# A change to a kernel

A Trainium2 kernel in raw Bass. Each change is traced through the code before it is run; then its result is given, and at the end why.

## The inputs

The reference program's inputs, by name, type and shape:

~~~text
x: float32 [16, 112, 112, 96]
L0_conv_qkv_w: float32 [96, 288]
L0_conv_qkv_b: float32 [288]
L0_conv_proj_w: float32 [96, 96]
L0_conv_proj_b: float32 [96]
L0_conv_rel_bias: float32 [169, 3]
L0_conv_ln1_g: float32 [96]
L0_conv_ln1_b: float32 [96]
L0_conv_ln2_g: float32 [96]
L0_conv_ln2_b: float32 [96]
L0_conv_fc1_w: float32 [96, 384]
L0_conv_fc1_b: float32 [384]
L0_conv_fc2_w: float32 [384, 96]
L0_conv_fc2_b: float32 [96]
L1_conv_dw_kernel: float32 [3, 3, 1, 96]
L1_conv_dw_bias: float32 [96]
L1_conv_pw_kernel: float32 [1, 1, 96, 96]
L1_conv_pw_bias: float32 [96]
L1_conv_gamma: float32 [96]
L1_conv_beta: float32 [96]
L1_conv_moving_mean: float32 [96]
L1_conv_moving_var: float32 [96]
~~~

## The kernel

This version passes the check below. Parts that the changes do not touch are left out, as marked.

~~~python
from contextlib import ExitStack
import numpy as np
import concourse.bass as bass
from concourse import mybir
ALU = mybir.AluOpType
ACT = mybir.ActivationFunctionType
F32 = mybir.dt.float32
AX_X = mybir.AxisListType.X
WS, SHIFT = 7, 3
NT = WS * WS
HW, C, HEADS = 112, 96, 3
HD = C // HEADS
NWIN = HW // WS
TOK = WS * HW
PT_ = WS * NWIN
HALF = TOK // 2
HID = 4 * C
MC = HID // 128
PAIRS = NWIN // 2
GROUPS = [(0, 3), (3, 3), (6, 2)]
HEAD_ORDER = ((0, 1, 2), (2, 0, 1))
HALVES = ((0, 4), (4, 3))
SCALE = float(HD) ** -0.5
LN_EPS, BN_EPS = 1e-4, 1e-3
MASKED = -100.0
MAP_W = HW + 2
AREA = 10
AREAS = 5
TOP_ROWS, LOW_ROWS = 5, 2
LOOP_FIRST = 5
UNROLL = 4
def swin_conv_kernel(nc, x, qkv_w, qkv_b, proj_w, proj_b, rel_bias_rt, ln1_g, ln1_b, ln2_g, ln2_b,
                     fc1_w, fc1_b, fc2_w, fc2_b, dw_kernel, dw_bias, pw_kernel, pw_bias, gamma, beta,
                     moving_mean, moving_var, eye, rolled_eye, mask, head_blocks, out):
    B = x.shape[0]
    NS = B * NWIN
    LOOPS = (NS - 2 - LOOP_FIRST) // UNROLL
    x_chunks = x.rearrange("b h (c j) f -> (b h c) (j f)", j=WS)
    out_rows = out.rearrange("b h w f -> (b h) w f")
    def nth(strip, tiles, tile):
        if isinstance(strip, int) and strip > NS - 1:
            return tiles * NS
        return tiles * strip + tile + 1
    def wait(eng, sem, count):
        if isinstance(count, int) and count <= 0:
            return
        eng.wait_ge(sem, count)
    def has(strip):
        return not isinstance(strip, int) or 0 <= strip < NS
    def start(value, most):
        if isinstance(value, int):
            return value
        return nc.s_assert_within(value, 0, most,
                                  skip_runtime_bounds_check_because="it follows from the strip's number")
    def steps(eng, step, first=-2):
        for t in range(first, LOOP_FIRST):
            step(t, t % UNROLL)
        with eng.Fori(0, LOOPS) as it:
            for u in range(UNROLL):
                step(it * UNROLL + (LOOP_FIRST + u), (LOOP_FIRST + u) % UNROLL)
        for t in range(LOOP_FIRST + UNROLL * LOOPS, NS + 3):
            step(t, t % UNROLL)
    def is_zero(value, period):
        return 1 - (value + period - 1) // period
    def area_of_strip(s):
        k = s % NWIN
        own = k % 2 + (k + 1) // NWIN + is_zero(s % (2 * NWIN), 2 * NWIN) * 3 \
            + is_zero((s + NWIN) % (2 * NWIN), 2 * NWIN) * 4
        return own * AREA
# ... lines 70 to 74 left out
    with ExitStack() as ctx:
        def sb(name, *shape):
            return ctx.enter_context(nc.sbuf_tensor(name, list(shape), F32))
        def sem(name):
            return ctx.enter_context(nc.semaphore(name))
# ... lines 80 to 90 left out
        bqkv = sb("bqkv", C, 3)
        bfc1 = sb("bfc1", 128, MC)
        minus_half = sb("minus_half", 128, WS)
        x_in = sb("x_in", PT_, 4, WS, C)
        xn = sb("xn", PT_, WS, C)
        x1 = sb("x1", PT_, WS, C)
        x1n = sb("x1n", PT_, WS, C)
        o_tile = sb("o_tile", HW, 2, WS, C)
        xT = sb("xT", C, NWIN, 2, 64)
        qT = sb("qT", C, TOK + 16)
        kbd = sb("kbd", C, HEADS + 1, TOK)
        prob = sb("prob", 128, PAIRS * HEADS, 64)
        vbd = sb("vbd", 128, 2, NWIN * C + HD)
        probT = sb("probT", 128, 4, 3, 128)
# ... lines 105 to 109 left out
        smax = sb("smax", 128, PAIRS * HEADS)
        ssum = sb("ssum", 128, PAIRS * HEADS)
        srec = sb("srec", 128, PAIRS * HEADS)
        ln = [{name: sb(f"{name}{i}", PT_, *shape) for name, shape in
               (("stats", (WS, 6)), ("sum", (WS,)), ("diff", (WS,)), ("dev", (WS,)), ("between", (WS,)),
                ("within", (WS,)), ("minus_mean", (WS,)), ("var_eps", (WS,)), ("rstd", (WS,)))} for i in (1, 2)]
        bank = [ctx.enter_context(nc.psum_tensor(f"bank{i}", [128, 512], F32)) for i in range(8)]
        const_loaded, rows_loaded = sem("const_loaded"), sem("rows_loaded")
        bias_loaded, bias_doubled, row_moved = sem("bias_loaded"), sem("bias_doubled"), sem("row_moved")
        pool_cleared, dve_set, pe_set, pool_set = sem("pool_cleared"), sem("dve_set"), sem("pe_set"), sem("pool_set")
        x_loaded = [sem(f"x_loaded{i}") for i in range(4)]
        out_stored = [sem(f"out_stored{i}") for i in range(2)]
        xt_psum, q_psum, k_psum, v_psum = sem("xt_psum"), sem("q_psum"), sem("k_psum"), sem("v_psum")
        s_psum, pt_psum, o_psum, proj_psum = sem("s_psum"), sem("pt_psum"), sem("o_psum"), sem("proj_psum")
        x1t_psum, h_psum, y_psum, yt_psum = sem("x1t_psum"), sem("h_psum"), sem("y_psum"), sem("yt_psum")
        pw_psum = sem("pw_psum")
        xt_ready, q_ready, k_ready, exp_done = sem("xt_ready"), sem("q_ready"), sem("k_ready"), sem("exp_done")
        pt_ready, o_ready, x1t_ready = sem("pt_ready"), sem("o_ready"), sem("x1t_ready")
        h_ready, ymap_ready = sem("h_ready"), sem("ymap_ready")
        s_biased, max_ready, sum_done, rec_ready = sem("s_biased"), sem("max_ready"), sem("sum_done"), sem("rec_ready")
        v_ready, y_ready, x1_ready, out_ready = sem("v_ready"), sem("y_ready"), sem("x1_ready"), sem("out_ready")
        stats_done = [sem("stats1_done"), sem("stats2_done")]
        parts_done = [sem("parts1_done"), sem("parts2_done")]
        halves_done = [sem("halves1_done"), sem("halves2_done")]
        ln_ready = [sem("ln1_ready"), sem("ln2_ready")]
        top_done, low_done = sem("top_done"), sem("low_done")
        shifted, p_ready = sem("shifted"), sem("p_ready")
        rstd_done = [sem("rstd1_done"), sem("rstd2_done")]
        xn_ready, x1n_ready = sem("xn_ready"), sem("x1n_ready")
        bias0 = hT[:, 0, 0:HEADS * NT]
        maskt = hT[:, 1, 0:4 * NT].rearrange("p (a b m) -> p a b m", a=2, b=2)
        pw_raw = hT[0:C, 2, 0:C]
# ... lines 142 to 148 left out
        inv_row, var_eps, row_a, row_b, pw_row, std_row, mh_row = (scratch[:, i * C:(i + 1) * C] for i in range(7))
        block = ctx.enter_context(nc.Block())
        @block.sync
        def _(sp):
# ... lines 153 to 167 left out
            def load(t, phase):
                s = t + 3
                if not has(s):
                    return
                slot = (phase + 3) % UNROLL
                wait(sp, x1_ready, nth(t - 1, 2, 1))
                image, k = s // NWIN, s % NWIN
                first = (image * HW + k * WS + SHIFT) * NWIN
                wrapped = (image * HW + (k + 1) % NWIN * WS) * NWIN
                top = (WS - SHIFT) * NWIN
                dst = x_in[:, slot].rearrange("p j f -> p (j f)")
                sp.dma_start(dst[0:top], x_chunks[bass.ds(start(first, B * HW * NWIN - top), top)]).then_inc(x_loaded[slot], 16)
                sp.dma_start(dst[top:PT_], x_chunks[bass.ds(start(wrapped, B * HW * NWIN - (PT_ - top)), PT_ - top)]).then_inc(x_loaded[slot], 16)
            def store(t, phase):
                i = t - 3
                if not has(i):
                    return
                slot = phase % 2
                wait(sp, out_ready, nth(i, 2, 1))
                image, k = i // NWIN, (i + 1) % NWIN
                top = image * HW + k * WS + 2
                low = image * HW + (k + 1) % NWIN * WS
                for row, at, n in ((top, 0, TOP_ROWS), (low, TOP_ROWS, LOW_ROWS)):
                    sp.dma_start(out_rows[bass.ds(start(row, B * HW - n), n)].rearrange("r w f -> w r f"),
                                 o_tile[:, slot, at:at + n]).then_inc(out_stored[slot], 16)
            def step(t, phase):
                load(t, phase)
                store(t, phase)
            sp.wait_ge(pool_cleared, 1)
            side = 2 * WS - 1
            for jx in range(WS):
                for ry in range(WS):
                    n = jx * WS + ry
                    src = rel_bias_rt[:, WS - 1 - jx:side - jx, WS - 1 - ry:side - ry]
                    sp.dma_start(bias0[n:n + 1], src).then_inc(bias_loaded, 16)
            load(-3, 1)
            load(-2, 2)
            sp.wait_ge(bias_loaded, 16 * NT)
            sp.dma_start(bias0[64:64 + NT], bias0[0:NT]).then_inc(bias_doubled, 16)
            sp.wait_ge(dve_set, 6)
            sp.dma_start(wproj[C:C + 1], proj_row).then_inc(row_moved, 16)
            sp.wait_ge(dve_set, 12)
            sp.dma_start(wpw[C:C + 1], pw_row).then_inc(row_moved, 16)
            steps(sp, step, first=-1)
            stores = [(NS + 1) // 2, NS // 2]
            sp.wait_ge(out_stored[1], 32 * stores[0])
            sp.wait_ge(out_stored[0], 32 * stores[1])
        @block.tensor
        def _(pe):
# ... lines 217 to 228 left out
            pe.wait_ge(row_moved, 32)
            pe.wait_ge(pool_cleared, 2)
            def scores(t):
                if not has(t):
                    return
                wait(pe, q_ready, nth(t, 2, 1))
                wait(pe, k_ready, nth(t, 2, 1))
                for g, (first, n) in enumerate(GROUPS):
                    if g == 0:
                        wait(pe, xt_ready, nth(t + 1, 2, 1))
                    elif g == 1:
                        wait(pe, out_ready, nth(t - 4, 2, 0))
                    else:
                        wait(pe, ymap_ready, nth(t - 2, 2, 1))
                    for p in range(n):
                        for side in range(2):
                            w = 2 * (first + p) + side
                            mm = pe.matmul(bank[g][64 * side:64 * side + 64, p * HEADS * NT:(p + 1) * HEADS * NT],
                                           qT[:, w * NT:w * NT + 64],
                                           kbd[:, 1 - (first + p) % 2:4 - (first + p) % 2, w * NT:(w + 1) * NT],
                                           start=True, stop=True)
                    mm.then_inc(s_psum, 1)
            def queries_keys(t):
                if not has(t + 1):
                    return
                wait(pe, xt_ready, nth(t + 1, 2, 1))
                for u in range(2):
                    if u == 0:
                        wait(pe, out_ready, nth(t - 4, 2, 1))
                    else:
                        wait(pe, ymap_ready, nth(t - 2, 2, 0))
                    pe.matmul(bank[3 + u][0:C, 0:HALF], wqkv[:, 0:C], xT[:, 8 * u:8 * u + 8, 0, 0:NT],
                              start=True, stop=True).then_inc(q_psum, 1)
                for u in range(2):
                    if u == 0:
                        wait(pe, x1_ready, nth(t - 1, 2, 0))
                    else:
                        wait(pe, o_ready, nth(t - 1, 2, 1))
                    pe.matmul(bank[5 + u][0:C, 0:HALF], wqkv[:, C:2 * C], xT[:, 8 * u:8 * u + 8, 0, 0:NT],
                              start=True, stop=True).then_inc(k_psum, 1)
            def values(t, tiles):
                if not has(t + 1):
                    return
                for i in tiles:
                    if i < 2:
                        wait(pe, s_biased, nth(t, 3, i + 1))
                    else:
                        wait(pe, q_ready, nth(t + 1, 2, i - 2))
                    for j in range(4):
                        w = 4 * i + j
                        mm = pe.matmul(bank[1 + i][:, j * C:(j + 1) * C], xT[:, w], wqkv[:, 2 * C:3 * C],
                                       start=True, stop=True)
                    mm.then_inc(v_psum, 1)
            def turn_x1(t):
                if not has(t - 1):
                    return
                wait(pe, x1n_ready, nth(t - 1, 1, 0))
                for i, (js, b) in enumerate(((range(0, 4), 7), (range(4, 7), 0))):
                    if i == 0:
                        wait(pe, x1_ready, nth(t - 1, 2, 1))
                    else:
                        wait(pe, s_biased, nth(t, 3, 0))
                    for a, j in enumerate(js):
                        mm = pe.transpose(bank[b][0:C, a * PT_:(a + 1) * PT_], x1n[:, j, :], ident[0:PT_, 0:PT_])
                    mm.then_inc(x1t_psum, 1)
            def mlp(t):
                if not has(t - 1):
                    return
                for i in range(2 * MC):
                    half, m = i // MC, i % MC
                    first, n = ((0, 4), (4, 3))[half]
                    if m == 0:
                        wait(pe, x1t_ready, nth(t - 1, 2, half))
                    if i < 2:
                        wait(pe, k_ready, nth(t + 1, 2, i))
                    elif i == 2:
                        wait(pe, x1t_ready, nth(t - 1, 2, 0))
                    else:
                        wait(pe, h_ready, nth(t - 1, 6, i - 3))
                    pe.matmul(bank[5 + i % 3][:, 0:n * PT_], w1[:, m * 128:(m + 1) * 128],
                              x1T[:, first * PT_:(first + n) * PT_], start=True, stop=True).then_inc(h_psum, 1)
                for half, (first, n) in enumerate(((0, 4), (4, 3))):
                    wait(pe, h_ready, nth(t - 1, 6, 3 * half + 2))
                    if half == 0:
                        wait(pe, x1t_ready, nth(t - 1, 2, 1))
                    else:
                        wait(pe, v_ready, nth(t + 1, 4, 0))
                    for a in range(n):
                        j = first + a
                        for m in range(MC):
                            mm = pe.matmul(bank[half][0:PT_, a * C:(a + 1) * C], hT[:, m, j * PT_:(j + 1) * PT_],
                                           w2[:, m, :], start=(m == 0), stop=(m == MC - 1))
                    mm.then_inc(y_psum, 1)
# ... lines 322 to 349 left out
            def attend(t, phase):
                if not has(t):
                    return
                turn_probs(t, 0)
                turn_probs(t, 1)
                turn_probs(t, 2)
                weigh_values(t, phase, 0)
                turn_probs(t, 3)
                for d in range(1, 4):
                    weigh_values(t, phase, d)
            def turn_x(t):
                if not has(t + 2):
                    return
                wait(pe, xn_ready, nth(t + 2, 1, 0))
                for i, (js, perm, b) in enumerate(((range(3, 7), ident[0:PT_, 0:PT_], 7),
                                                   (range(0, 3), roll[:], 0))):
                    if i == 0:
                        wait(pe, h_ready, nth(t - 1, 6, 5))
                    else:
                        wait(pe, y_ready, nth(t - 1, 2, 0))
                    for a, j in enumerate(js):
                        mm = pe.transpose(bank[b][0:C, a * PT_:(a + 1) * PT_], xn[:, j, :], perm)
                    mm.then_inc(xt_psum, 1)
            def pointwise(t):
                if not has(t - 3):
                    return
                wait(pe, top_done, nth(t - 3, 9, 8))
                wait(pe, low_done, nth(t - 3, 9, 8))
                for i, (first, n, b) in enumerate(((0, 4, 1), (4, 3, 3))):
                    if i == 0:
                        wait(pe, y_ready, nth(t - 1, 2, 1))
                    else:
                        wait(pe, pt_ready, nth(t, 4, 1))
                    for a in range(n):
                        mm = pe.matmul(bank[b][0:HW, a * C:(a + 1) * C], acc[:, first + a, :], wpw[:],
                                       start=True, stop=True)
                    mm.then_inc(pw_psum, 1)
            def turn_y(t):
                if not has(t - 1):
                    return
                for i, (first, n, b) in enumerate(((0, 4, 4), (4, 3, 2))):
                    wait(pe, y_ready, nth(t - 1, 2, i))
                    wait(pe, pt_ready, nth(t, 4, i + 2))
                    for a in range(n):
                        mm = pe.transpose(bank[b][0:C, a * PT_:(a + 1) * PT_], x1[:, first + a, :],
                                          ident[0:PT_, 0:PT_])
                    mm.then_inc(yt_psum, 1)
            def project(t):
                if not has(t):
                    return
                wait(pe, o_ready, nth(t, 2, 1))
                for i, (first, n, b) in enumerate(((0, 4, 5), (4, 3, 7))):
                    if i == 1:
                        wait(pe, xt_ready, nth(t + 2, 2, 0))
                    for a in range(n):
                        j = first + a
                        col = j - SHIFT if j >= SHIFT else j - SHIFT + WS
                        mm = pe.matmul(bank[b][0:PT_, a * C:(a + 1) * C],
                                       attnT[:, col * WS:(col + 1) * WS, :], wproj[:],
                                       start=True, stop=True)
                    mm.then_inc(proj_psum, 1)
            def step(t, phase):
                scores(t)
                queries_keys(t)
                values(t, range(0, 3))
                turn_x1(t)
                values(t, range(3, 4))
                mlp(t)
                attend(t, phase)
                turn_x(t)
                pointwise(t)
                turn_y(t)
                project(t)
            steps(pe, step)
        @block.scalar
        def _(act):
            act.wait_ge(dve_set, 14)
            act.wait_ge(pool_cleared, 2)
            def exps(t):
                if not has(t):
                    return
                for g, (first, n) in enumerate(GROUPS):
                    wait(act, shifted, nth(t, 3, g))
                    p = prob[:, HEADS * first:HEADS * (first + n), 0:NT]
                    act.activation(p, p, ACT.Exp).then_inc(exp_done, 1)
            def queries_keys(t):
                if not has(t + 1):
                    return
                wait(act, s_psum, nth(t, 3, 2))
                for u in range(2):
                    wait(act, q_psum, nth(t + 1, 2, u))
                    act.activation(qT[:, u * HALF:(u + 1) * HALF], bank[3 + u][0:C, 0:HALF], ACT.Identity,
                                   bias=bqkv[:, 0:1], scale=SCALE).then_inc(q_ready, 1)
                for u in range(2):
                    wait(act, k_psum, nth(t + 1, 2, u))
                    for h in range(HEADS):
                        hp = slice(h * HD, (h + 1) * HD)
                        dst = kbd[hp, h + 1, u * HALF:(u + 1) * HALF]
                        src = bank[5 + u][hp, 0:HALF]
                        if h == HEADS - 1:
                            dst = kbd[hp, 0:4:3, u * HALF:(u + 1) * HALF]
                            src = src.unsqueeze(1).broadcast_to([HD, 2, HALF])
                        last = act.activation(dst, src, ACT.Identity, bias=bqkv[hp, 1:2])
                    last.then_inc(k_ready, 1)
            def x1_turned(t):
                if not has(t - 1):
                    return
                wait(act, h_psum, nth(t - 2, 6, 5))
                for i, (first, n, b) in enumerate(((0, 4, 7), (4, 3, 0))):
                    wait(act, x1t_psum, nth(t - 1, 2, i))
                    act.copy(x1T[:, first * PT_:(first + n) * PT_], bank[b][0:C, 0:n * PT_]).then_inc(x1t_ready, 1)
            def gelus(t):
                if not has(t - 1):
                    return
                wait(act, y_psum, nth(t - 2, 2, 1))
                for i in range(2 * MC):
                    half, m = i // MC, i % MC
                    first, n = ((0, 4), (4, 3))[half]
                    wait(act, h_psum, nth(t - 1, 6, i))
                    act.activation(hT[:, m, first * PT_:(first + n) * PT_], bank[5 + i % 3][:, 0:n * PT_],
                                   ACT.Gelu_apprx_tanh, bias=bfc1[:, m:m + 1]).then_inc(h_ready, 1)
            def probs_turned(t):
                if not has(t):
                    return
                wait(act, o_psum, nth(t - 1, 2, 1))
                for d in range(4):
                    wait(act, pt_psum, nth(t, 4, d))
                    act.copy(probT[:, d].rearrange("p i n -> p (i n)"), bank[(2, 3, 4, 2)[d]][:, 0:384])\
                        .then_inc(pt_ready, 1)
            def attention_out(t):
                if not has(t):
                    return
                wait(act, proj_psum, nth(t - 1, 2, 1))
                far = (WS - SHIFT) * WS
                for u in range(2):
                    wait(act, o_psum, nth(t, 2, u))
                    src = bank[5 + u][0:C, 0:8 * NT].rearrange("p (w n) -> p w n", w=8)
                    dst = attnT[0:C].rearrange("p n w -> p w n")
                    act.copy(dst[:, 8 * u:8 * u + 8, 0:far], src[:, :, 0:far])
                    inner = 8 - u
                    last = act.copy(dst[:, 8 * u + 1:8 * u + 1 + inner, far:], src[:, 0:inner, far:])
                    if u == 1:
                        last = act.copy(dst[:, 0, far:], src[:, 7, far:])
                    last.then_inc(o_ready, 1)
            def x_turned(t):
                if not has(t + 2):
                    return
                wait(act, v_psum, nth(t + 1, 4, 3))
                for i, (first, n, b) in enumerate(((0, 4, 7), (4, 3, 0))):
                    wait(act, xt_psum, nth(t + 2, 2, i))
                    src = bank[b][0:C, 0:n * PT_].rearrange("p (n w) -> p n w", w=NWIN)
                    src = src.unsqueeze(1).broadcast_to([C, 2, n * WS, NWIN])
                    dst = xT[:].rearrange("p w d n -> p d n w")[:, :, first * WS:(first + n) * WS, :]
                    act.copy(dst, src).then_inc(xt_ready, 1)
            def into_map(t, phase):
# ... lines 505 to 515 left out
                for i, ((first, n), b) in enumerate(zip(HALVES, (4, 2))):
                    wait(act, yt_psum, nth(s, 2, i))
                    src = bank[b][0:C, 0:n * PT_].rearrange("p (j r c) -> p j r c", j=n, r=WS)
                    for r0, nr, row in parts:
                        dst = ymap[:, bass.ds(start(row, AREAS * AREA - nr), nr), 1:1 + HW].rearrange("p r (c j) -> p j r c", j=WS)
                        last = act.activation(dst[:, first:first + n], src[:, :, r0:r0 + nr, :], ACT.Relu,
                                              bias=cols[:, 4:5])
                    last.then_inc(ymap_ready, 1)
            def step(t, phase):
                exps(t)
                queries_keys(t)
                x1_turned(t)
                gelus(t)
                probs_turned(t)
                attention_out(t)
                x_turned(t)
                into_map(t, phase)
            steps(act, step)
        @block.vector
        def _(dve):
# ... lines 536 to 572 left out
            def add_bias(t, phase, g):
                if not has(t):
                    return
                first, n = GROUPS[g]
                if g == 0:
                    wait(dve, pt_psum, nth(t - 1, 4, 3))
                wait(dve, s_psum, nth(t, 3, g))
                which = (t % NWIN + 1) // NWIN if phase == UNROLL - 1 else 0
                bias = (table[:, which] if isinstance(which, int) else table[:, bass.ds(start(which, 1), 1)].squeeze(1))
                dst = prob[:, HEADS * first:HEADS * (first + n), 0:NT]
                dve.tensor_tensor(dst,
                                  bank[g][:, 0:n * HEADS * NT].rearrange("p (a m) -> p a m", m=NT),
                                  bias[:, HEADS * first:HEADS * (first + n)],
                                  ALU.add).then_inc(s_biased, 1)
                wait(dve, s_biased, nth(t, 3, g))
                dve.tensor_reduce(smax[:, HEADS * first:HEADS * (first + n)], dst, AX_X, ALU.max)\
                    .then_inc(max_ready, 1)
            def add_up(t, g):
                if not has(t):
                    return
                first, n = GROUPS[g]
                at = slice(HEADS * first, HEADS * (first + n))
                wait(dve, exp_done, nth(t, 3, g))
                p = prob[:, HEADS * first:HEADS * (first + n), 0:NT]
                dve.tensor_reduce(ssum[:, at], p, AX_X, ALU.add).then_inc(sum_done, 1)
                wait(dve, sum_done, nth(t, 3, g))
                dve.reciprocal(srec[:, at], ssum[:, at]).then_inc(rec_ready, 1)
            def tap(t, i):
                c = t - 3
                if not has(c):
                    return
                dy, dx = i // 3 - 1, i % 3
                top = area_below_strip(c) + 1 + dy
                low = top + TOP_ROWS + ((c + 1) % NWIN + 1) // NWIN
                if i == 0:
                    wait(dve, ymap_ready, nth(c + 1, 2, 1))
                    wait(dve, pw_psum, nth(t - 4, 2, 1))
                for row, at, n, done in ((top, 0, TOP_ROWS, top_done), (low, TOP_ROWS, LOW_ROWS, low_done)):
                    src = ymap[:, bass.ds(start(row, AREAS * AREA - n), n), dx:dx + HW]
                    dst = acc[0:C, at:at + n, :]
                    if i == 0:
                        dve.tensor_scalar(dst, src, taps[:, 0:1], None, ALU.mult).then_inc(done, 1)
                    else:
                        wait(dve, done, nth(c, 9, i - 1))
                        dve.scalar_tensor_tensor(out=dst, in0=src, scalar=taps[:, i:i + 1], in1=dst,
                                                 op0=ALU.mult, op1=ALU.add).then_inc(done, 1)
            def values(t, phase, i):
                if not has(t + 1):
                    return
                wait(dve, o_psum, nth(t - 1, 2, 1))
                wait(dve, v_psum, nth(t + 1, 4, i))
                dst = vbd[:, (phase + 1) % 2, 4 * i * C:4 * (i + 1) * C].rearrange("p (w f) -> p w f", w=4)
                dve.tensor_tensor(dst, bank[1 + i][:, 0:4 * C].rearrange("p (w f) -> p w f", w=4), heads[:],
                                  ALU.mult).then_inc(v_ready, 1)
# ... lines 627 to 637 left out
                dve.tensor_scalar(b["minus_mean"][:], b["sum"][:], -0.5, None, ALU.mult)
                dve.scalar_tensor_tensor(out=b["between"][:], in0=b["diff"][:], scalar=0.25, in1=b["diff"][:],
                                         op0=ALU.mult, op1=ALU.mult)
                dve.tensor_scalar(b["within"][:], b["dev"][:], 1.0 / C, eps, ALU.mult, ALU.add)\
                    .then_inc(halves_done[which], 1)
                wait(dve, halves_done[which], nth(s, 1, 0))
                dve.tensor_tensor(b["var_eps"][:], b["between"][:], b["within"][:], ALU.add)\
                    .then_inc(ln_ready[which], 1)
            def norm_x(t, phase):
                if not has(t + 2):
                    return
                slot = (phase + 2) % UNROLL
                wait(dve, xn_ready, nth(t + 1, 1, 0))
                wait(dve, x_loaded[slot], 32 * ((t + 2) // UNROLL + 1))
                norm_stats(0, t + 2, x_in[:, slot], LN_EPS)
            def add_x1(t):
                if not has(t - 1):
                    return
                wait(dve, x1n_ready, nth(t - 1, 1, 0))
                wait(dve, x1_ready, nth(t - 1, 2, 1))
                for i, (first, n) in enumerate(((0, 4), (4, 3))):
                    wait(dve, y_psum, nth(t - 1, 2, i))
                    js = slice(first, first + n)
                    dve.tensor_tensor(x1[:, js], bank[i][0:PT_, 0:n * C].rearrange("p (j f) -> p j f", j=n),
                                      x1[:, js], ALU.add).then_inc(y_ready, 1)
            def outputs(t, phase):
                if not has(t - 3):
                    return
                slot = phase % 2
                wait(dve, out_stored[slot], 32 * ((t - 3) // 2))
                for i, (first, n, b) in enumerate(((0, 4, 1), (4, 3, 3))):
                    wait(dve, pw_psum, nth(t - 3, 2, i))
                    dve.tensor_copy(o_tile[:, slot, first:first + n],
                                    bank[b][0:HW, 0:n * C].rearrange("p (r f) -> p r f", r=n))\
                        .then_inc(out_ready, 1)
            def add_x(t, phase):
                if not has(t):
                    return
                wait(dve, yt_psum, nth(t - 1, 2, 1))
                for i, (first, n, b) in enumerate(((0, 4, 5), (4, 3, 7))):
                    wait(dve, proj_psum, nth(t, 2, i))
                    js = slice(first, first + n)
                    dve.tensor_tensor(x1[:, js], bank[b][0:PT_, 0:n * C].rearrange("p (j f) -> p j f", j=n),
                                      x_in[:, phase, js], ALU.add).then_inc(x1_ready, 1)
                wait(dve, x1_ready, nth(t, 2, 1))
                norm_stats(1, t, x1, LN_EPS)
            def step(t, phase):
                for g in range(3):
                    add_bias(t, phase, g)
                    tap(t, g)
                for g in range(3):
                    add_up(t, g)
                    if g < 2:
                        tap(t, 3 + g)
                for i in range(4):
                    values(t, phase, i)
                    tap(t, 5 + i)
                norm_x(t, phase)
                add_x1(t)
                outputs(t, phase)
                add_x(t, phase)
            steps(dve, step)
        @block.gpsimd
        def _(pool):
            pool.memset(bias0, 0.0).then_inc(pool_cleared, 1)
            pool.memset(mh_row, -0.5)
            pool.memset(minus_half[:], -0.5)
            pool.memset(kbd[:], 0.0)
            pool.memset(prob[:], 0.0)
            pool.memset(vbd[:, :, NWIN * C:], 0.0)
            pool.memset(xT[:], 0.0)
            pool.memset(qT[:, TOK:], 0.0)
            pool.memset(ymap[:], 0.0).then_inc(pool_cleared, 1)
            pool.wait_ge(pool_cleared, 2)
            pool.wait_ge(dve_set, 8)
            pool.tensor_tensor(std_row, var_eps, mh_row, ALU.pow).then_inc(pool_set, 1)
            def shift(t, g):
                if not has(t):
                    return
                first, n = GROUPS[g]
                wait(pool, max_ready, nth(t, 3, g))
                p = prob[:, HEADS * first:HEADS * (first + n), 0:NT]
                m = smax[:, HEADS * first:HEADS * (first + n)].unsqueeze(2).broadcast_to([128, HEADS * n, NT])
                pool.tensor_tensor(p, p, m, ALU.subtract).then_inc(shifted, 1)
            def divide(t, g):
                if not has(t):
                    return
                first, n = GROUPS[g]
                wait(pool, rec_ready, nth(t, 3, g))
                p = prob[:, HEADS * first:HEADS * (first + n), 0:NT]
                r = srec[:, HEADS * first:HEADS * (first + n)].unsqueeze(2).broadcast_to([128, HEADS * n, NT])
                pool.tensor_tensor(p, p, r, ALU.mult).then_inc(p_ready, 1)
            def root(which, s):
                b = ln[which]
                wait(pool, ln_ready[which], nth(s, 1, 0))
                pool.tensor_tensor(b["rstd"][:], b["var_eps"][:], minus_half[0:PT_], ALU.pow)\
                    .then_inc(rstd_done[which], 1)
            def apply(which, dst, src, ready):
                b = ln[which]
                for j in range(WS):
                    last = pool.tensor_scalar(dst[:, j], src[:, j], b["minus_mean"][:, j:j + 1],
                                              b["rstd"][:, j:j + 1], ALU.add, ALU.mult)
                last.then_inc(ready, 1)
            def step(t, phase):
                shift(t, 0)
                shift(t, 1)
                if has(t - 1):
                    root(1, t - 1)
                    wait(pool, x1t_psum, nth(t - 2, 2, 1))
                    wait(pool, rstd_done[1], nth(t - 1, 1, 0))
                shift(t, 2)
                if has(t - 1):
                    apply(1, x1n, x1, x1n_ready)
                divide(t, 0)
                divide(t, 1)
                if has(t + 2):
                    root(0, t + 2)
                    wait(pool, xt_psum, nth(t + 1, 2, 1))
                    wait(pool, rstd_done[0], nth(t + 2, 1, 0))
                divide(t, 2)
                if has(t + 2):
                    apply(0, xn, x_in[:, (phase + 2) % UNROLL], xn_ready)
            steps(pool, step)
_F = "float32"
_BLOCK = "L0_conv_"
_CONV = "L1_conv_"
_INS = ([_BLOCK + n for n in ("qkv_w", "qkv_b", "proj_w", "proj_b", "rel_bias", "ln1_g", "ln1_b", "ln2_g", "ln2_b",
# ... lines 765 to 790 left out
def kernel(**inputs):
# ... lines 792 to 795 left out
    def give(name, a):
        a = np.ascontiguousarray(a)
        arrays[name] = a
        args.append(nc.dram_tensor(name, a.shape, mybir.dt.from_np(a.dtype), kind="ExternalInput").ap())
# ... lines 800 to 815 left out
    args.append(nc.dram_tensor("out_0", shape, F32, kind="ExternalOutput").ap())
# ... lines 817 to 820 left out
~~~

## The check

Each version is built for the chip and then run in the instruction-level simulator with its race detector on. The run must end, and the outputs must be finite and agree with the reference within bounds. A version can fail by a data race, a semaphore race, a deadlock, NaN or inf, wrong values, a read of memory that it has not written, or a refusal by the build. The simulator fills memory that was never written with NaN and refuses most reads of bytes that still belong to an earlier tile.

## Change 1, to the kernel above

~~~diff
--- before.py
+++ after.py
@@ -27,14 +27,15 @@
 AREA = 10
 AREAS = 5
 TOP_ROWS, LOW_ROWS = 5, 2
-LOOP_FIRST = 5
+LOOP_FIRST = 6
+KEYS = 4 * 16
 UNROLL = 4
 def swin_conv_kernel(nc, x, qkv_w, qkv_b, proj_w, proj_b, rel_bias_rt, ln1_g, ln1_b, ln2_g, ln2_b,
                      fc1_w, fc1_b, fc2_w, fc2_b, dw_kernel, dw_bias, pw_kernel, pw_bias, gamma, beta,
                      moving_mean, moving_var, eye, rolled_eye, mask, head_blocks, out):
     B = x.shape[0]
     NS = B * NWIN
-    LOOPS = (NS - 2 - LOOP_FIRST) // UNROLL
+    LOOPS = (NS - 3 - LOOP_FIRST) // UNROLL
     x_chunks = x.rearrange("b h (c j) f -> (b h c) (j f)", j=WS)
     out_rows = out.rearrange("b h w f -> (b h) w f")
     def nth(strip, tiles, tile):
@@ -58,7 +59,7 @@
         with eng.Fori(0, LOOPS) as it:
             for u in range(UNROLL):
                 step(it * UNROLL + (LOOP_FIRST + u), (LOOP_FIRST + u) % UNROLL)
-        for t in range(LOOP_FIRST + UNROLL * LOOPS, NS + 3):
+        for t in range(LOOP_FIRST + UNROLL * LOOPS, NS + 4):
             step(t, t % UNROLL)
     def is_zero(value, period):
         return 1 - (value + period - 1) // period
@@ -98,6 +99,7 @@
         o_tile = sb("o_tile", HW, 2, WS, C)
         xT = sb("xT", C, NWIN, 2, 64)
         qT = sb("qT", C, TOK + 16)
+        kT = sb("kT", C, TOK)
         kbd = sb("kbd", C, HEADS + 1, TOK)
         prob = sb("prob", 128, PAIRS * HEADS, 64)
         vbd = sb("vbd", 128, 2, NWIN * C + HD)
@@ -112,22 +114,25 @@
         srec = sb("srec", 128, PAIRS * HEADS)
         ln = [{name: sb(f"{name}{i}", PT_, *shape) for name, shape in
                (("stats", (WS, 6)), ("sum", (WS,)), ("diff", (WS,)), ("dev", (WS,)), ("between", (WS,)),
-                ("within", (WS,)), ("minus_mean", (WS,)), ("var_eps", (WS,)), ("rstd", (WS,)))} for i in (1, 2)]
+                ("within", (WS,)), ("minus_mean", (WS,)), ("var_eps", (WS,)), ("rstd", (WS,)),
+                ("offset", (WS,)))} for i in (1, 2)]
         bank = [ctx.enter_context(nc.psum_tensor(f"bank{i}", [128, 512], F32)) for i in range(8)]
         const_loaded, rows_loaded = sem("const_loaded"), sem("rows_loaded")
         bias_loaded, bias_doubled, row_moved = sem("bias_loaded"), sem("bias_doubled"), sem("row_moved")
         pool_cleared, dve_set, pe_set, pool_set = sem("pool_cleared"), sem("dve_set"), sem("pe_set"), sem("pool_set")
         x_loaded = [sem(f"x_loaded{i}") for i in range(4)]
         out_stored = [sem(f"out_stored{i}") for i in range(2)]
+        k_ready = sem("k_ready")
         xt_psum, q_psum, k_psum, v_psum = sem("xt_psum"), sem("q_psum"), sem("k_psum"), sem("v_psum")
         s_psum, pt_psum, o_psum, proj_psum = sem("s_psum"), sem("pt_psum"), sem("o_psum"), sem("proj_psum")
         x1t_psum, h_psum, y_psum, yt_psum = sem("x1t_psum"), sem("h_psum"), sem("y_psum"), sem("yt_psum")
         pw_psum = sem("pw_psum")
-        xt_ready, q_ready, k_ready, exp_done = sem("xt_ready"), sem("q_ready"), sem("k_ready"), sem("exp_done")
+        xt_ready, q_ready, k_copied, exp_done = sem("xt_ready"), sem("q_ready"), sem("k_copied"), sem("exp_done")
         pt_ready, o_ready, x1t_ready = sem("pt_ready"), sem("o_ready"), sem("x1t_ready")
-        h_ready, ymap_ready = sem("h_ready"), sem("ymap_ready")
+        h_ready, ymap_ready, out_ready = sem("h_ready"), sem("ymap_ready"), sem("out_ready")
+        xn_ready, x1n_ready = sem("xn_ready"), sem("x1n_ready")
         s_biased, max_ready, sum_done, rec_ready = sem("s_biased"), sem("max_ready"), sem("sum_done"), sem("rec_ready")
-        v_ready, y_ready, x1_ready, out_ready = sem("v_ready"), sem("y_ready"), sem("x1_ready"), sem("out_ready")
+        v_ready, y_ready, x1_ready = sem("v_ready"), sem("y_ready"), sem("x1_ready")
         stats_done = [sem("stats1_done"), sem("stats2_done")]
         parts_done = [sem("parts1_done"), sem("parts2_done")]
         halves_done = [sem("halves1_done"), sem("halves2_done")]
@@ -135,7 +140,7 @@
         top_done, low_done = sem("top_done"), sem("low_done")
         shifted, p_ready = sem("shifted"), sem("p_ready")
         rstd_done = [sem("rstd1_done"), sem("rstd2_done")]
-        xn_ready, x1n_ready = sem("xn_ready"), sem("x1n_ready")
+        scale_ready = [sem("scale1_ready"), sem("scale2_ready")]
         bias0 = hT[:, 0, 0:HEADS * NT]
         maskt = hT[:, 1, 0:4 * NT].rearrange("p (a b m) -> p a b m", a=2, b=2)
         pw_raw = hT[0:C, 2, 0:C]
@@ -178,8 +183,16 @@
                 dst = x_in[:, slot].rearrange("p j f -> p (j f)")
                 sp.dma_start(dst[0:top], x_chunks[bass.ds(start(first, B * HW * NWIN - top), top)]).then_inc(x_loaded[slot], 16)
                 sp.dma_start(dst[top:PT_], x_chunks[bass.ds(start(wrapped, B * HW * NWIN - (PT_ - top)), PT_ - top)]).then_inc(x_loaded[slot], 16)
+            def spread_keys(t):
+                if not has(t + 1):
+                    return
+                wait(sp, s_psum, nth(t, 3, 2))
+                wait(sp, k_copied, nth(t + 1, 2, 1))
+                for h, part in ((0, 1), (1, 2), (2, 0), (2, 3)):
+                    hp = slice(h * HD, (h + 1) * HD)
+                    sp.dma_start(kbd[hp, part, :], kT[hp, :]).then_inc(k_ready, 16)
             def store(t, phase):
-                i = t - 3
+                i = t - 4
                 if not has(i):
                     return
                 slot = phase % 2
@@ -192,6 +205,7 @@
                                  o_tile[:, slot, at:at + n]).then_inc(out_stored[slot], 16)
             def step(t, phase):
                 load(t, phase)
+                spread_keys(t)
                 store(t, phase)
             sp.wait_ge(pool_cleared, 1)
             side = 2 * WS - 1
@@ -201,14 +215,14 @@
                     src = rel_bias_rt[:, WS - 1 - jx:side - jx, WS - 1 - ry:side - ry]
                     sp.dma_start(bias0[n:n + 1], src).then_inc(bias_loaded, 16)
             load(-3, 1)
-            load(-2, 2)
             sp.wait_ge(bias_loaded, 16 * NT)
             sp.dma_start(bias0[64:64 + NT], bias0[0:NT]).then_inc(bias_doubled, 16)
             sp.wait_ge(dve_set, 6)
             sp.dma_start(wproj[C:C + 1], proj_row).then_inc(row_moved, 16)
             sp.wait_ge(dve_set, 12)
             sp.dma_start(wpw[C:C + 1], pw_row).then_inc(row_moved, 16)
-            steps(sp, step, first=-1)
+            sp.wait_ge(pool_cleared, 2)
+            steps(sp, step)
             stores = [(NS + 1) // 2, NS // 2]
             sp.wait_ge(out_stored[1], 32 * stores[0])
             sp.wait_ge(out_stored[0], 32 * stores[1])
@@ -232,12 +246,12 @@
                 if not has(t):
                     return
                 wait(pe, q_ready, nth(t, 2, 1))
-                wait(pe, k_ready, nth(t, 2, 1))
+                wait(pe, k_ready, KEYS * nth(t, 1, 0))
                 for g, (first, n) in enumerate(GROUPS):
                     if g == 0:
                         wait(pe, xt_ready, nth(t + 1, 2, 1))
                     elif g == 1:
-                        wait(pe, out_ready, nth(t - 4, 2, 0))
+                        wait(pe, y_ready, nth(t - 2, 2, 1))
                     else:
                         wait(pe, ymap_ready, nth(t - 2, 2, 1))
                     for p in range(n):
@@ -254,7 +268,7 @@
                 wait(pe, xt_ready, nth(t + 1, 2, 1))
                 for u in range(2):
                     if u == 0:
-                        wait(pe, out_ready, nth(t - 4, 2, 1))
+                        wait(pe, pt_ready, nth(t - 1, 4, 1))
                     else:
                         wait(pe, ymap_ready, nth(t - 2, 2, 0))
                     pe.matmul(bank[3 + u][0:C, 0:HALF], wqkv[:, 0:C], xT[:, 8 * u:8 * u + 8, 0, 0:NT],
@@ -266,10 +280,10 @@
                         wait(pe, o_ready, nth(t - 1, 2, 1))
                     pe.matmul(bank[5 + u][0:C, 0:HALF], wqkv[:, C:2 * C], xT[:, 8 * u:8 * u + 8, 0, 0:NT],
                               start=True, stop=True).then_inc(k_psum, 1)
-            def values(t, tiles):
+            def values(t):
                 if not has(t + 1):
                     return
-                for i in tiles:
+                for i in range(4):
                     if i < 2:
                         wait(pe, s_biased, nth(t, 3, i + 1))
                     else:
@@ -286,8 +300,10 @@
                 for i, (js, b) in enumerate(((range(0, 4), 7), (range(4, 7), 0))):
                     if i == 0:
                         wait(pe, x1_ready, nth(t - 1, 2, 1))
+                        wait(pe, out_ready, nth(t - 4, 2, 0))
                     else:
                         wait(pe, s_biased, nth(t, 3, 0))
+                        wait(pe, out_ready, nth(t - 4, 2, 1))
                     for a, j in enumerate(js):
                         mm = pe.transpose(bank[b][0:C, a * PT_:(a + 1) * PT_], x1n[:, j, :], ident[0:PT_, 0:PT_])
                     mm.then_inc(x1t_psum, 1)
@@ -300,7 +316,7 @@
                     if m == 0:
                         wait(pe, x1t_ready, nth(t - 1, 2, half))
                     if i < 2:
-                        wait(pe, k_ready, nth(t + 1, 2, i))
+                        wait(pe, k_copied, nth(t + 1, 2, i))
                     elif i == 2:
                         wait(pe, x1t_ready, nth(t - 1, 2, 0))
                     else:
@@ -371,15 +387,15 @@
                         mm = pe.transpose(bank[b][0:C, a * PT_:(a + 1) * PT_], xn[:, j, :], perm)
                     mm.then_inc(xt_psum, 1)
             def pointwise(t):
-                if not has(t - 3):
-                    return
-                wait(pe, top_done, nth(t - 3, 9, 8))
-                wait(pe, low_done, nth(t - 3, 9, 8))
-                for i, (first, n, b) in enumerate(((0, 4, 1), (4, 3, 3))):
+                if not has(t - 4):
+                    return
+                wait(pe, top_done, nth(t - 4, 9, 8))
+                wait(pe, low_done, nth(t - 4, 9, 8))
+                for i, ((first, n), b) in enumerate(zip(HALVES, (7, 0))):
                     if i == 0:
-                        wait(pe, y_ready, nth(t - 1, 2, 1))
-                    else:
-                        wait(pe, pt_ready, nth(t, 4, 1))
+                        wait(pe, x1_ready, nth(t - 1, 2, 1))
+                    else:
+                        wait(pe, s_biased, nth(t, 3, 0))
                     for a in range(n):
                         mm = pe.matmul(bank[b][0:HW, a * C:(a + 1) * C], acc[:, first + a, :], wpw[:],
                                        start=True, stop=True)
@@ -411,13 +427,12 @@
             def step(t, phase):
                 scores(t)
                 queries_keys(t)
-                values(t, range(0, 3))
+                pointwise(t)
+                values(t)
                 turn_x1(t)
-                values(t, range(3, 4))
                 mlp(t)
                 attend(t, phase)
                 turn_x(t)
-                pointwise(t)
                 turn_y(t)
                 project(t)
             steps(pe, step)
@@ -425,13 +440,13 @@
         def _(act):
             act.wait_ge(dve_set, 14)
             act.wait_ge(pool_cleared, 2)
-            def exps(t):
-                if not has(t):
-                    return
-                for g, (first, n) in enumerate(GROUPS):
-                    wait(act, shifted, nth(t, 3, g))
-                    p = prob[:, HEADS * first:HEADS * (first + n), 0:NT]
-                    act.activation(p, p, ACT.Exp).then_inc(exp_done, 1)
+            def exps(t, g):
+                if not has(t):
+                    return
+                first, n = GROUPS[g]
+                wait(act, shifted, nth(t, 3, g))
+                p = prob[:, HEADS * first:HEADS * (first + n), 0:NT]
+                act.activation(p, p, ACT.Exp).then_inc(exp_done, 1)
             def queries_keys(t):
                 if not has(t + 1):
                     return
@@ -440,17 +455,27 @@
                     wait(act, q_psum, nth(t + 1, 2, u))
                     act.activation(qT[:, u * HALF:(u + 1) * HALF], bank[3 + u][0:C, 0:HALF], ACT.Identity,
                                    bias=bqkv[:, 0:1], scale=SCALE).then_inc(q_ready, 1)
+                wait(act, k_ready, KEYS * nth(t, 1, 0))
                 for u in range(2):
                     wait(act, k_psum, nth(t + 1, 2, u))
-                    for h in range(HEADS):
-                        hp = slice(h * HD, (h + 1) * HD)
-                        dst = kbd[hp, h + 1, u * HALF:(u + 1) * HALF]
-                        src = bank[5 + u][hp, 0:HALF]
-                        if h == HEADS - 1:
-                            dst = kbd[hp, 0:4:3, u * HALF:(u + 1) * HALF]
-                            src = src.unsqueeze(1).broadcast_to([HD, 2, HALF])
-                        last = act.activation(dst, src, ACT.Identity, bias=bqkv[hp, 1:2])
-                    last.then_inc(k_ready, 1)
+                    act.activation(kT[:, u * HALF:(u + 1) * HALF], bank[5 + u][0:C, 0:HALF], ACT.Identity,
+                                   bias=bqkv[:, 1:2]).then_inc(k_copied, 1)
+            def outputs(t, phase):
+                if not has(t - 4):
+                    return
+                slot = phase % 2
+                wait(act, out_stored[slot], 32 * ((t - 4) // 2))
+                for i, ((first, n), b) in enumerate(zip(HALVES, (7, 0))):
+                    wait(act, pw_psum, nth(t - 4, 2, i))
+                    act.copy(o_tile[:, slot, first:first + n],
+                             bank[b][0:HW, 0:n * C].rearrange("p (r f) -> p r f", r=n)).then_inc(out_ready, 1)
+            def normalise(which, s, dst, src, ready):
+                b = ln[which]
+                wait(act, scale_ready[which], nth(s, 1, 0))
+                for j in range(WS):
+                    last = act.activation(dst[:, j], src[:, j], ACT.Identity, bias=b["offset"][:, j:j + 1],
+                                          scale=b["rstd"][:, j:j + 1])
+                last.then_inc(ready, 1)
             def x1_turned(t):
                 if not has(t - 1):
                     return
@@ -522,10 +547,19 @@
                                               bias=cols[:, 4:5])
                     last.then_inc(ymap_ready, 1)
             def step(t, phase):
-                exps(t)
                 queries_keys(t)
+                outputs(t, phase)
+                if has(t - 1):
+                    wait(act, x1t_psum, nth(t - 2, 2, 1))
+                    normalise(1, t - 1, x1n, x1, x1n_ready)
+                exps(t, 0)
+                exps(t, 1)
                 x1_turned(t)
+                exps(t, 2)
                 gelus(t)
+                if has(t + 2):
+                    wait(act, xt_psum, nth(t + 1, 2, 1))
+                    normalise(0, t + 2, xn, x_in[:, (phase + 2) % UNROLL], xn_ready)
                 probs_turned(t)
                 attention_out(t)
                 x_turned(t)
@@ -584,9 +618,13 @@
                                   bank[g][:, 0:n * HEADS * NT].rearrange("p (a m) -> p a m", m=NT),
                                   bias[:, HEADS * first:HEADS * (first + n)],
                                   ALU.add).then_inc(s_biased, 1)
+            def find_max(t, g):
+                if not has(t):
+                    return
+                first, n = GROUPS[g]
+                at = slice(HEADS * first, HEADS * (first + n))
                 wait(dve, s_biased, nth(t, 3, g))
-                dve.tensor_reduce(smax[:, HEADS * first:HEADS * (first + n)], dst, AX_X, ALU.max)\
-                    .then_inc(max_ready, 1)
+                dve.tensor_reduce(smax[:, at], prob[:, at, 0:NT], AX_X, ALU.max).then_inc(max_ready, 1)
             def add_up(t, g):
                 if not has(t):
                     return
@@ -660,16 +698,6 @@
                     js = slice(first, first + n)
                     dve.tensor_tensor(x1[:, js], bank[i][0:PT_, 0:n * C].rearrange("p (j f) -> p j f", j=n),
                                       x1[:, js], ALU.add).then_inc(y_ready, 1)
-            def outputs(t, phase):
-                if not has(t - 3):
-                    return
-                slot = phase % 2
-                wait(dve, out_stored[slot], 32 * ((t - 3) // 2))
-                for i, (first, n, b) in enumerate(((0, 4, 1), (4, 3, 3))):
-                    wait(dve, pw_psum, nth(t - 3, 2, i))
-                    dve.tensor_copy(o_tile[:, slot, first:first + n],
-                                    bank[b][0:HW, 0:n * C].rearrange("p (r f) -> p r f", r=n))\
-                        .then_inc(out_ready, 1)
             def add_x(t, phase):
                 if not has(t):
                     return
@@ -684,17 +712,23 @@
             def step(t, phase):
                 for g in range(3):
                     add_bias(t, phase, g)
-                    tap(t, g)
                 for g in range(3):
-                    add_up(t, g)
-                    if g < 2:
-                        tap(t, 3 + g)
-                for i in range(4):
-                    values(t, phase, i)
-                    tap(t, 5 + i)
+                    find_max(t, g)
+                tap(t, 0)
+                tap(t, 1)
+                values(t, phase, 0)
+                values(t, phase, 1)
+                add_up(t, 0)
+                add_up(t, 1)
+                values(t, phase, 2)
+                values(t, phase, 3)
+                add_up(t, 2)
                 norm_x(t, phase)
+                tap(t, 2)
+                tap(t, 3)
                 add_x1(t)
-                outputs(t, phase)
+                for i in range(4, 9):
+                    tap(t, i)
                 add_x(t, phase)
             steps(dve, step)
         @block.gpsimd
@@ -732,31 +766,19 @@
                 wait(pool, ln_ready[which], nth(s, 1, 0))
                 pool.tensor_tensor(b["rstd"][:], b["var_eps"][:], minus_half[0:PT_], ALU.pow)\
                     .then_inc(rstd_done[which], 1)
-            def apply(which, dst, src, ready):
-                b = ln[which]
-                for j in range(WS):
-                    last = pool.tensor_scalar(dst[:, j], src[:, j], b["minus_mean"][:, j:j + 1],
-                                              b["rstd"][:, j:j + 1], ALU.add, ALU.mult)
-                last.then_inc(ready, 1)
+                wait(pool, rstd_done[which], nth(s, 1, 0))
+                pool.tensor_tensor(b["offset"][:], b["minus_mean"][:], b["rstd"][:], ALU.mult)\
+                    .then_inc(scale_ready[which], 1)
             def step(t, phase):
+                if has(t - 1):
+                    root(1, t - 1)
                 shift(t, 0)
                 shift(t, 1)
-                if has(t - 1):
-                    root(1, t - 1)
-                    wait(pool, x1t_psum, nth(t - 2, 2, 1))
-                    wait(pool, rstd_done[1], nth(t - 1, 1, 0))
                 shift(t, 2)
-                if has(t - 1):
-                    apply(1, x1n, x1, x1n_ready)
-                divide(t, 0)
-                divide(t, 1)
+                for g in range(3):
+                    divide(t, g)
                 if has(t + 2):
                     root(0, t + 2)
-                    wait(pool, xt_psum, nth(t + 1, 2, 1))
-                    wait(pool, rstd_done[0], nth(t + 2, 1, 0))
-                divide(t, 2)
-                if has(t + 2):
-                    apply(0, xn, x_in[:, (phase + 2) % UNROLL], xn_ready)
             steps(pool, step)
 _F = "float32"
 _BLOCK = "L0_conv_"
~~~

### Trace

1. The diff in order.
 - `LOOP_FIRST` 5→6, `LOOPS` shifted, tail range to `NS + 4`; `KEYS = 64`.
 - New SBUF `kT` [96, 784] and `offset` [112, 7]; new semaphores `k_copied`, `scale_ready`; `k_ready` becomes a DMA count.
 - SP: `spread_keys`, `store` for strip t-4, `load(-2, 2)` dropped, a `pool_cleared` wait added, steps from -2.
 - PE: `scores` waits on `k_ready`, bank 1 on `y_ready`; queries' bank 3 on `pt_ready`; `turn_x1` gains `out_ready` waits; `mlp` uses `k_copied`; `pointwise` takes strip t-4, uses banks 7 and 0 and moves before `values`.
 - ACT: `exps` split, keys go to `kT`, and `outputs` and `normalise` arrive from DVE and Pool.
 - DVE: `find_max` split out, taps reordered, `outputs` removed. Pool: `apply` removed, `offset` added.

2. Loop arithmetic. The first loop t is 6 with phase 2, and 6 % 4 = 2. NS = 16B. The last loop t is at most NS-4, so `load` reaches strip NS-1 at most. Strip t-4 is 2 at t=6. The tail runs to t=NS+3, where strip NS-1 is stored. The ending store counts swap slots, but NS is even, so both are NS/2.

3. Startup load: `steps(sp, step)` calls step(-2, 2), whose `load` is the removed call. `spread_keys(-2)` has no strip -1. `wait(sp, x1_ready, nth(-3, 2, 1))` is negative and skipped.

4. Keys. For t=-1, ACT fills `kT`, raising `k_copied` to 2; SP waits for 2 and issues four DMAs, making 64. `scores(0)` waits 64*nth(0,1,0) = 64. For t=0, ACT waits for 64 before rewriting `kT`, and SP waits for `s_psum` 3 before rewriting `kbd`. Can DMAs of two strips mix in the count? SP's next batch follows `k_copied`, which follows ACT's wait for the full earlier 64, so no. Parts (0,1), (1,2), (2,0), (2,3) match the old copies. The Trainium skill's DMA page says only the full count means all data landed, and full multiples are waited for. SP waits `pool_cleared` 2 before its first write after the memset.

5. Banks for a middle trip. Bank 1: the step t-1 `mlp` second half is read by `add_x1`, closed by `y_ready` nth(t-2,2,1). Bank 3: last user is `turn_probs` d=1, closed by `pt_ready` nth(t-1,4,1). At t=0 that wait is skipped, yet DVE reads bank 3 in `values(-1)`. `queries_keys(0)` waits for `xt_ready` of strip 1, which needs `xn_ready`, `scale_ready` and `norm_x(-1)`, behind DVE's `values(-1)`; VectorE is FIFO. Closed.

6. `pointwise(t)` in the middle. Bank 7 was read by `add_x(t-1)`: `x1_ready` nth(t-1,2,1). Bank 0 was read by `add_bias(t,0)`: `s_biased`. The results are read by ACT's `outputs(t)`; PE's next users are `turn_x1(t)`, banks 7 and 0, which now wait on both counts of `out_ready` nth(t-4,...). This holds while `turn_x1` runs.

7. Normalisation. `offset = minus_mean * rstd`, then `rstd*x + offset`, equals the old form. `rstd` and `offset` are reused only after `ln_ready` of the next strip, behind DVE's wait on `xn_ready` or `x1n_ready`. `xn` and `x1n` are overwritten after `xt_psum` and `x1t_psum`. The pointer operands are [112, 1] in SBUF, which ACTIVATE accepts.

8. Cycles. DVE's tap(t,0) waits for `pw_psum` of strip t-4. PE issues that after `scores(t)`; its inputs are taps from DVE step t-1 and `add_bias(t,0)`, which DVE runs earlier in step t. ACT's `outputs` waits for the same `pw_psum` and old stores. ACT's first normalise precedes `exps`, but its inputs come from DVE step t-1 and Pool's first action. No cycle appears.

9. The drain. For t=NS, `turn_x1(NS)` still has strip NS-1 and waits for `out_ready` of strip NS-4. For t=NS+1, `turn_x1` meets `if not has(t - 1): return` with t-1 = NS, so its new `out_ready` waits are not executed. `pointwise(NS+1)` has written banks 7 and 0 with strip NS-3, and ACT's `outputs(NS+1)` copies them. What orders PE's next write of those banks after that copy?

10. PE after `pointwise(NS+1)`: `values`, `turn_x1`, `mlp`, `attend`, `turn_x`, `turn_y` and `project` return; at NS+2, `scores` and `queries_keys` return. `pointwise(NS+2)` follows, with strip NS-2. Its waits are `top_done` and `low_done` at 9(NS-1), `x1_ready` at 2NS and `s_biased` at 3NS. The last two were met by step NS-1's work.

11. Can `top_done` carry the order? Strip NS-2's taps run in DVE step NS+1. Tap 0 waits for `ymap_ready` of strip NS-1 and for `pw_psum` of strip NS-3. The former's data come from `turn_y(NS)`, so it is ACT's step NS work (part of `into_map` is left out, but its printed wait is `yt_psum` of the strip it writes), before `outputs(NS+1)` in ACT's order. The latter says the matmuls finished, not that ACT copied them. No DVE line waits on `out_ready`. In the version before, `outputs` sat on DVE ahead of the next step's taps, so `top_done` carried the order; the move to ACT removes that, and `pointwise` has no replacement.

12. Thus PE's write to `bank[7][0:HW, ...]` in `pointwise(NS+2)` and ACT's `act.copy` from the same bytes in `outputs(NS+1)` are unordered; bank 0 likewise, and again between `outputs(NS+2)` and `pointwise(NS+3)`. ACT may also be held at `out_stored` while PE and DVE go on. The Trainium skill's PSUM page says hardware does not arbitrate a TensorE write against a ScalarE read of one bank and quadrant; it raises a collision.

13. Remaining: `o_tile` reuse waits for 32*((t-4)//2), correct per slot. `acc` reuse is held by `pw_psum`. `kT` adds about 3 KiB per partition; the total cannot be formed from the printed lines.

14. Weighing: keys, normalisation and steady-state banks close. The drain leaves two pairs of PSUM accesses with no happens-before path, regardless of input. Typical timing may keep them apart, since eighteen taps lie between, but a detector following semaphores should report it. The forecast is a data race on banks 7 and 0 in the last steps.

Verdict before the run: it fails with a data race (chance of passing: 12 in 100).

### Result

The version failed with a data race.

~~~text
PsumBankConflict: PSUM bank conflict (core 0): PE WRITE(bank7) and the earlier Activation READ(bank7) both use PSUM bank 7, partitions 0-31, and nothing orders them: the earlier instruction is Activation instruction #11899 and engine PE is only synchronized with Activation instructions through #11898.
Prior Instruction I-5862 : ACT TensorCopy wait:S[pw_psum]>=507 out=[dt.float32@o_tile_set+672:[[1344, 112], [1, 384]]] in=[dt.float32@bank7_set:[[512, 112], [1, 384]]]  update:S[out_ready]++1
Current Instruction I-4074 :  PE Matmult wait:S[x1_ready]>=512 out=[dt.float32@bank7_set:[[512, 112], [1, 96]]] in=[dt.float32@wpw_set:[[96, 97], [1, 96]], dt.float32@acc_set:[[784, 97], [1, 112]]] start_tensor_calc=True stop_tensor_calc=True tile_size=(128, 128) tile_position=(0, 0) 
~~~

## Trying a fix

Steps 9 to 12 found this. `pw_psum` 507 is 2*253+1, so NS is 256, and ACT instruction 11899 is the bank 7 copy of strip 253 in `outputs(257)`; the matmul holding `x1_ready` 512 belongs to `pointwise(258)`. Bank 0 needs the same order.

~~~diff
--- before.py
+++ after.py
@@ -393,4 +393,5 @@
                 wait(pe, low_done, nth(t - 4, 9, 8))
                 for i, ((first, n), b) in enumerate(zip(HALVES, (7, 0))):
+                    wait(pe, out_ready, nth(t - 5, 2, i))
                     if i == 0:
                         wait(pe, x1_ready, nth(t - 1, 2, 1))
~~~

Each half of `pointwise(t)` now waits for ACT's copy of the same half of strip t-5, so banks 7 and 0 are ordered in both late steps. At t=4 the counts are -1 and 0, which `wait` skips; earlier trips already met them in `turn_x1(t-1)`. ACT's earlier copy needs only finished matmuls and old stores, so no cycle forms. A fault in the last steps that the first message hid remains the main risk. Chance of passing: 90 in 100.

The patched version passed the check.

The pass confirms the fault: the patch cures it and keeps the change. In the last two steps `pointwise` gives up running ahead of ACT's copy of the same half; elsewhere the waits are redundant. By the printed lines, a wait in `tap` for `out_ready` of strip t-4 before tap 0 would carry the order too; it was not run. The forecast's "needs only finished matmuls and old stores" is false: ACT is in order, so its earlier work, partly left out, precedes the copy. The patched version was not run on a chip.

## Why change 1 failed

A TensorE write to a PSUM bank has to be ordered after another engine's last read of the same bank and quadrant; the end of the matmuls that filled it is not enough. The Trainium skill's PSUM page agrees: hardware does not arbitrate the two in one bank and quadrant. Before the change, the copy's place in DVE's order gave that in the drain. By that page, an overlap on a chip would raise a collision error and can read wrong data.

The trace in hindsight. The trace's forecast was right. Steps 9 to 12 decided it: the return of `turn_x1` in the drain, then the failed search for order through `top_done`. Step 14's "two pairs of PSUM accesses" is false: step 12's own list gives four, banks 7 and 0 at each of two transitions. Step 11 leans on `into_map`, and its "No DVE line waits on `out_ready`" on DVE's code, both partly left out; the message bears its conclusion out. The message names only the first bank 7 pair; the patched version orders the other three with the same line, which no run tested pair by pair. Its pass also agrees with the closures on keys, normalisation and cycles.

To carry over. When a PSUM evacuation moves to another engine, follow the next writer's waits to that copy in the drain steps too, where a function that held the ordering wait in steady state returns early.
